# A change to a kernel

A Trainium2 kernel in raw Bass. Each change is traced through the code before it is run; then its result is given, and at the end why.

## The inputs

From the reference program:

~~~python
kernel_name = 'mk_seq_preln_d1_jaxref_r8_bb5e73'
~~~

The reference program's inputs, by name, type and shape:

~~~text
L0_attn_x: float32 [4, 1024, 128]
L0_attn_Wp: float32 [128, 128]
L0_attn_bp: float32 [128]
L0_attn_Wq: float32 [128, 128]
L0_attn_bq: float32 [128]
L0_attn_Wk: float32 [128, 128]
L0_attn_bk: float32 [128]
L0_attn_Wv: float32 [128, 128]
L0_attn_bv: float32 [128]
L0_attn_Wo: float32 [128, 128]
L0_attn_bo: float32 [128]
L0_ffn_shared_w1: float32 [512, 128]
L0_ffn_shared_b1: float32 [512]
L0_ffn_shared_w2: float32 [128, 512]
L0_ffn_shared_b2: float32 [128]
L0_ffn_router_w: float32 [8, 128]
L0_ffn_router_b: float32 [8]
L0_ffn_spec_w1: float32 [8, 512, 128]
L0_ffn_spec_b1: float32 [8, 512]
L0_ffn_spec_w2: float32 [8, 128, 512]
L0_ffn_spec_b2: float32 [8, 128]
~~~

## The kernel

This version passes the check below. Parts that the changes do not touch are left out, as marked.

~~~python
import concourse.bass as bass
from concourse import mybir
from contextlib import ExitStack
P = 128
BATCHES, SEQ, D = 4, 1024, 128
TOKENS = BATCHES * SEQ
HEADS = 16
HEAD_DIM = D // HEADS
NEIGH = 3
FF = 512
FC = FF // P
EXPERTS = 8
EPS = 1e-5
TB = SEQ // P
TILES = TOKENS // P
GROUPS = P // HEADS
GT = SEQ // GROUPS
SLOT = 512
SJ = SLOT // P
# ... lines 20 to 22 left out
ROW = D + 2
SLOT_TILES = 2 * TOKENS // SLOT + EXPERTS - 1
PAD_TOKEN = 4 * TOKENS
SH_TILES = TOKENS // SLOT
def preln_local_attention_moe(nc, x, wp, bp, wqkv_t, bqkv, wo_t, bo, sw1_t, sb1, sw2_t, sb2, rw_t, rb,
# ... lines 28 to 35 left out
    yg = nc.dram_tensor("expert_outputs", (2 * TOKENS, D), fp32, kind="Internal").ap()
    with ExitStack() as ctx:
        def sb(name, shape, dt=fp32):
            return ctx.enter_context(nc.sbuf_tensor(name, shape, dt))
        def sem(name):
            return ctx.enter_context(nc.semaphore(name))
        bank = [ctx.enter_context(nc.psum_tensor(f"bank{i}", [P, 512], fp32)) for i in range(8)]
        ident = sb("ident", [P, P])
        score_mask = sb("score_mask", [P, 2 * P - HEADS])
        expand = sb("expand", [P, GROUPS, P], fp32r)
        before = sb("before", [P, P], bf16)
        ones_bf = sb("ones_bf", [P, P], bf16)
# ... lines 48 to 53 stand in the diff
        wcomb = sb("wcomb", [P, 3 * D])
        bp_sb = sb("bp_sb", [P, 1])
        bqkv_sb = sb("bqkv_sb", [P, 3])
        bcomb = sb("bcomb", [P, 3])
# ... lines 58 to 62 left out
        rb_bc = sb("rb_bc", [P, EXPERTS])
        x_all = sb("x_all", [P, TILES, D])
        rows = [sb(f"rows{i}", [P, TB, ROW]) for i in range(2)]
        xt_hi = sb("xt_hi", [P, TOKENS], fp32r)
        xt_lo = sb("xt_lo", [P, TOKENS], fp32r)
        gate1 = sb("gate1", [P, TILES])
        gate2 = sb("gate2", [P, TILES])
        pos1 = sb("pos1", [P, TILES], int32)
        pos2 = sb("pos2", [P, TILES], int32)
        w_all = sb("w_all", [P, EXPERTS, 4, FF], fp32r)
        b_all = sb("b_all", [P, EXPERTS, FC + 1])
# ... lines 74 to 80 stand in the diff
        stage = [xt_hi[:, i * 4 * FF:(i + 1) * 4 * FF].rearrange("p (w f) -> p w f", w=4) for i in range(2)]
        xs_hi = [xt_lo[:, i * 2 * SLOT:(i * 2 + 1) * SLOT] for i in range(2)]
        xs_lo = [xt_lo[:, (i * 2 + 1) * SLOT:(i + 1) * 2 * SLOT] for i in range(2)]
        ARENA = 2 * SEQ + NEIGH * 512 + 3 * (SEQ + 2) + NEIGH * SEQ
        arena = sb("arena", [P, ARENA])
        at = [0]
        def piece(n):
            at[0] += n
            assert at[0] <= ARENA
            return arena[:, at[0] - n:at[0]]
        xn = piece(TB * D).rearrange("p (t d) -> p t d", d=D)
        xnt = piece(SEQ)
        piece(NEIGH * 512 - SEQ)
        weighted = arena[:, TB * D:TB * D + NEIGH * 512].rearrange("p (n t) -> p n t", n=NEIGH)
        q_sb = piece(SEQ)
        k_sb = piece(SEQ + 2)
        v_sb = [piece(SEQ + 2) for _ in range(2)]
        prod = piece(NEIGH * SEQ).rearrange("p (n t) -> p n t", n=NEIGH)
        expand_raw = prod[:, 0, :]
        at[0] = 0
        h_sb = piece(FC * SLOT).rearrange("p (c t) -> p c t", c=FC)
        yt = [piece(SLOT) for _ in range(2)]
        y_sb = [piece(SLOT).rearrange("p (j d) -> p j d", j=SJ) for _ in range(2)]
        xs = [piece(SJ * ROW).rearrange("p (j d) -> p j d", j=SJ) for _ in range(2)]
# ... lines 105 to 112 stand in the diff
        shift = sb("shift", [P, TILES])
        st2 = sb("st2", [P, TB, 6])
# ... lines 115 to 123 left out
        lg = sb("lg", [P, TB, EXPERTS])
        cand = sb("cand", [P, TB, EXPERTS])
        sel1 = sb("sel1", [P, TB, EXPERTS])
        sel2 = sb("sel2", [P, TB, EXPERTS])
        either = sb("either", [P, TB, EXPERTS], bf16)
# ... lines 129 to 136 stand in the diff
        n_tiles = sb("n_tiles", [P, EXPERTS])
        ends = sb("ends", [P, 4, 4 + EXPERTS])
# ... lines 139 to 143 left out
        slot_row = sb("slot_row", [P, SLOT_TILES], int32)
        slot_w = sb("slot_w", [P, SLOT_TILES], int32)
# ... lines 146 to 158 stand in the diff
        pool_step, dve_step, act_step = sem("pool_step"), sem("dve_step"), sem("act_step")
        comb_ready = sem("comb_ready")
# ... lines 161 to 164 left out
        proj_ready = sem("proj_ready")
        proj_out = sem("proj_out")
# ... lines 167 to 173 left out
        weighted_v = sem("weighted_v")
# ... lines 175 to 181 left out
        xt_hi_done, xt_lo_done = sem("xt_hi_done"), sem("xt_lo_done")
# ... lines 183 to 186 left out
        gap_ready, gap_exp = sem("gap_ready"), sem("gap_exp")
        routed = sem("routed")
# ... lines 189 to 195 stand in the diff
            def __init__(self, name):
                self.rows_in = [sem(f"{name}_rows_in{i}") for i in range(2)]
                self.w_in = [[sem(f"{name}_w{layer}_in{i}") for i in range(2)] for layer in (1, 2)]
                self.tin = sem(f"{name}_tin")
                self.xs_hi = sem(f"{name}_xs_hi")
                self.xs_lo = sem(f"{name}_xs_lo")
# ... lines 202 to 212 left out
        sh, ex = Phase("sh"), Phase("ex")
# ... lines 214 to 216 left out
            def link(ins):
                n[0] += 1
                ins.then_inc(signal, 1)
                eng.wait_ge(signal, n[0])
            return link
        def wait(eng, signal, value):
            if not isinstance(value, int) or value > 0:
                eng.wait_ge(signal, value)
# ... lines 225 to 229 left out
        def pipeline(eng, tiles, ahead, behind, step):
            first, last = behind + behind % 2, tiles - 1 - ahead
            if (last - first) % 2 == 0:
                last -= 1
            for i in range(-ahead, first):
                step(eng, i, i % 2, i // 2)
            steady(eng, first, last, step)
            for i in range(last + 1, tiles + behind):
                step(eng, i, i % 2, i // 2)
# ... lines 239 to 245 stand in the diff
                e = None
            else:
                e = (n - 2) // 2
                src, dst = (ew1_t, ew2_t)[n % 2][e], w_all[:, e]
            dst = sw[:, :, :] if e is None else w_all[:, e, :, :]
            return src, dst[:, 2 * (n % 2), :], dst[:, 2 * (n % 2) + 1, :]
        @block.sync
        def _(sp):
            for b in range(BATCHES):
# ... lines 255 to 267 stand in the diff
                row = sp.value_load(pad_at[0:1, e:e + 1], min_val=e * REGION, max_val=e * REGION + TOKENS)
                sp.dma_start(xg[bass.ds(row, SLOT), :].rearrange("(j p) c -> p j c", p=P),
# ... lines 270 to 272 left out
            sp.wait_ge(pad_out, 16 * (EXPERTS + 1))
# ... lines 274 to 280 stand in the diff
                    k = i + 2
                    wait(sp, ex.tin, k - 1)
                    wait(sp, ex.idx, k - 1)
                    row = sp.value_load(slot_row[0:1, bass.ds(k, 1)], min_val=0, max_val=PAD_ROW)
                    sp.dma_start(xs[par], xg[bass.ds(row, SLOT), :].rearrange("(j p) c -> p j c", p=P))\
                        .then_inc(ex.rows_in[par], 16)
                if runs(i, -1, SLOT_TILES):
                    k = i + 1
                    e = sp.value_load(slot_w[0:1, bass.ds(k, 1)], min_val=0, max_val=EXPERTS - 1)
                    for layer, used in enumerate((ex.up, ex.down)):
                        wait(sp, used, FC * (k - 1))
                        sp.dma_start(stage[1 - par][:, 2 * layer:2 * layer + 2, :].bitcast(fp32),
                                     w_all[:, bass.ds(e, 1), 2 * layer:2 * layer + 2, :]
                                     .rearrange("p a w f -> p (a w) f").bitcast(fp32))\
                            .then_inc(ex.w_in[layer][1 - par], 16)
            pipeline(sp, SLOT_TILES, 2, 0, load_tile)
# ... lines 297 to 310 stand in the diff
            link = chain(pool, pool_step)
            g = nc.gpsimd
            link(g.memset(ident[:, :], 0.0))
            link(g.affine_select(out=ident[:, :], in_=ident[:, :], compare_op=ALU.not_equal, fill=1.0,
                                 base=0, pattern=[[-1, P]], channel_multiplier=1))
            link(g.memset(half_neg[:, :], -0.5))
            def add_bo(b):
                pool.wait_ge(norm1, b + 1)
                pool.wait_ge(w_in, W_LOADS)
# ... lines 320 to 329 stand in the diff
                link(g.tensor_scalar_add(rstd[:, cols], mv[:, cols, 1], EPS))
                g.tensor_tensor(rstd[:, cols], rstd[:, cols], half_neg[:, cols], ALU.pow).then_inc(pow1, 1)
            scale1(0)
            link(g.memset(score_mask[:, :], 1.0))
            link(g.affine_select(out=score_mask[:, :], in_=score_mask[:, :], compare_op=ALU.is_ge, fill=0.0,
                                 base=HEAD_DIM * (P - HEADS), pattern=[[-HEAD_DIM, 2 * P - HEADS]],
# ... lines 336 to 357 left out
            pieces = iter(range(WEIGHT_PIECES))
            for b in range(BATCHES + 2):
# ... lines 360 to 366 stand in the diff
                        pool.wait_ge(scattered[c - 2], 16 * 2 * TB)
                    link(g.iota(rows[c % 2][:, :, D:D + 1], pattern=[[2 * P, TB], [0, 1]], base=2 * c * SEQ,
                                channel_multiplier=2, allow_small_or_imprecise_dtypes=True))
                    pool.wait_ge(norm2, c + 1)
                    pool.wait_ge(routed, c + 1)
# ... lines 372 to 398 left out
        def _(act):
# ... lines 400 to 413 left out
            def transposed2(act, a, c):
                if 0 <= c < BATCHES:
                    for j in range(2):
                        act.wait_ge(t2_ready, 2 * c + j + 1)
                        a.activation(xt_hi[:, c * SEQ + j * 512:c * SEQ + (j + 1) * 512], bank[5 + j][:, :],
                                     ACT.Copy).then_inc(xt_hi_done, 1)
            def probs_high(act, a, c):
                if 0 <= c < BATCHES:
# ... lines 422 to 431 stand in the diff
                                        bias=sh[:, src_tile + t:src_tile + t + 1],
                                        scale=r[:, src_tile + t:src_tile + t + 1])
                last.then_inc(done, 1)
            def norm1_batch(b):
# ... lines 436 to 486 stand in the diff
                    act.wait_ge(act_step, c + 1)
                    a.activation(newton[:, :], newton[:, :], ACT.Exp, scale=-0.5).then_inc(rough2, 1)
                    act.wait_ge(shift2_done, c + 1)
                    if c >= 2:
# ... lines 491 to 499 stand in the diff
                    a.activation(xs_hi[1 - par], bank[TIN][:, :], ACT.Copy).then_inc(ph.xs_hi, 1)
                if runs(i, 0, tiles):
# ... lines 502 to 527 stand in the diff
            link = chain(dve, dve_step)
            def stats(b, buf, out_mv, done):
                for t in range(TB):
                    last = v.bn_stats(buf[:, t, :], x_all[:, b * TB + t, :])
# ... lines 532 to 555 left out
            v.tensor_tensor(rw_lo[:, :], rw_sb[:, :], rw_hi[:, :].bitcast(fp32), ALU.subtract).then_inc(rw_split, 1)
            dve.wait_ge(const_ready, 1)
            for b in range(1, BATCHES):
                shift1(b)
# ... lines 560 to 566 stand in the diff
                dve.wait_ge(exps, c + 1)
                link(v.tensor_reduce(inv[:, :], soft[:, :, :].rearrange("p n t -> p t n"), X, ALU.add))
                link(v.reciprocal(inv[:, :], inv[:, :]))
                v.tensor_tensor(soft[:, :, :], soft[:, :, :], inv[:, :].unsqueeze(1).to_broadcast([P, NEIGH, GT]),
                                ALU.mult).then_inc(probs, 1)
# ... lines 572 to 574 left out
            def products(b):
                dve.wait_ge(proj_out, 8 * b + 8)
                dve.wait_ge(halo, b + 1)
                wait(dve, scores, b)
                for n in range(NEIGH):
                    v.tensor_tensor(prod[:, n, :], q_sb, k_sb[:, n:n + SEQ], ALU.mult).then_inc(prod_done, 1)
# ... lines 581 to 588 left out
            def residual(c):
                dve.wait_ge(bo_added, c + 1)
                for j in range(2):
                    dve.wait_ge(y_ready, 2 * c + j + 1)
                    part = x_all[:, c * TB + 4 * j:c * TB + 4 * j + 4, :]
                    v.tensor_tensor(part, bank[5 + j][:, :].rearrange("p (t d) -> p t d", d=D), part, ALU.add)\
                        .then_inc(resid, 1)
                dve.wait_ge(resid, 2 * (c + 1))
# ... lines 597 to 602 stand in the diff
                link(v.tensor_scalar(rstd2[:, :], rstd2[:, :], -0.5, 1.5, ALU.mult, ALU.add))
                link(v.tensor_tensor(rstd2[:, :], rstd2[:, :], newton[:, :], ALU.mult))
                v.scalar_tensor_tensor(shift2[:, :], mv2[:, :, 0], -1.0, rstd2[:, :], ALU.mult, ALU.mult)\
                    .then_inc(shift2_done, 1)
            def transposed2(c):
                for j in range(2):
                    dve.wait_ge(xt_hi_done, 2 * c + j + 1)
                    cols = slice(c * SEQ + j * 512, c * SEQ + (j + 1) * 512)
                    v.tensor_tensor(xt_lo[:, cols], bank[5 + j][:, :], xt_hi[:, cols].bitcast(fp32), ALU.subtract)\
                        .then_inc(xt_lo_done, 1)
            over = lambda m: m[:, :].unsqueeze(2).to_broadcast([P, TB, EXPERTS])
# ... lines 614 to 621 stand in the diff
                    link(v.tensor_tensor(cand[:, :, :], cand[:, :, :], by_expert(rank_weight), ALU.mult))
                    link(v.tensor_reduce(km[:, :], cand[:, :, :], X, ALU.max))
                    link(v.tensor_tensor(sel[:, :, :], cand[:, :, :], over(km), ALU.is_equal))
                    if sel is sel1:
                        if c >= 2:
                            dve.wait_ge(scattered[c - 2], 16 * 2 * TB)
# ... lines 628 to 666 stand in the diff
            link(v.tensor_single_scalar(n_int[:, :], n_int[:, :], SLOT.bit_length() - 1, ALU.arith_shift_right))
# ... lines 668 to 683 left out
            dve.wait_ge(bias_in, 16 * 3)
            link(v.tensor_tensor(passed, region_start[:, :].unsqueeze(1).to_broadcast(of),
                                 row_of[:, :].unsqueeze(2).to_broadcast(of), ALU.is_equal))
            for part in range(FC + 1):
# ... lines 688 to 695 stand in the diff
                                           slot_expert[:, bass.ds(k, 1)], xs[kpar][:, :, D],
                                           ALU.is_equal, ALU.add).then_inc(ph.idx, 1)
                    dve.wait_ge(ph.xs_hi, k + 1)
                    v.tensor_tensor(xs_lo[kpar], bank[TIN][:, :], xs_hi[kpar].bitcast(fp32),
                                    ALU.subtract).then_inc(ph.xs_lo, 1)
                if runs(i, 0, tiles):
                    for c in range(FC):
                        dve.wait_ge(ph.gelu, FC * i + c + 1)
                        wait(dve, ph.down, FC * (i - 1) + c + 1)
                        v.tensor_copy(h_hi[:, c, :], h_sb[:, c, :]).then_inc(ph.h_hi, 1)
# ... lines 706 to 726 stand in the diff
                ins.then_inc(summed, 1)
        @block.tensor
        def _(pe):
            m = nc.tensor
            pe.wait_ge(w_in, W_LOADS)
            m.matmul(bank[0][:, 0:3 * D], wp_sb[:, :], wqkv_sb[:, :], start=True, stop=True)
            for i in range(3):
                last = m.matmul(bank[1][:, i:i + 1], wqkv_sb[:, i * D:(i + 1) * D], bp_sb[:, :], start=True, stop=True)
            last.then_inc(comb_ready, 1)
            pe.wait_ge(comb_w, 1)
            pe.wait_ge(comb_b, 1)
            def project(b, uses):
# ... lines 739 to 744 stand in the diff
                        for t in range(4):
                            last = m.transpose(to[:, t * D:(t + 1) * D], xn[:, 4 * j + t, :], ident[:, :])
                    else:
                        if j == 2:
                            pe.wait_ge(proj_out, 8 * b + 2)
                        w = (j - 2) // 2
                        last = m.matmul(to[:, :], wcomb[:, w * D:(w + 1) * D], xnt[:, (j % 2) * 512:(j % 2 + 1) * 512],
                                        start=True, stop=True)
                    last.then_inc(proj_ready, 1)
            def score(b):
                pe.wait_ge(prod_done, NEIGH * (b + 1))
                wait(pe, shifted, b)
# ... lines 757 to 763 stand in the diff
                pe.wait_ge(probs_lo, c + 1)
                for n in range(NEIGH):
                    use = (2 * c + half) * NEIGH + n
                    wait(pe, weighted_v, use - 1)
                    for k in range(4):
                        to = bank[3 + use % 2][:, k * GT:(k + 1) * GT]
                        mask = expand[:, 4 * half + k, :]
                        m.matmul(to, mask, p_hi[:, n, :], start=True, stop=False)
                        last = m.matmul(to, mask, p_lo[:, n, :], start=False, stop=True)
                    last.then_inc(spread, 1)
            def out_project(c, half):
                pe.wait_ge(weighted_v, (2 * c + half + 1) * NEIGH)
                wait(pe, xt_lo_done, 2 * (c - 1) + half + 1 if c else 0)
                for t in range(4):
                    for n in range(NEIGH):
                        last = m.matmul(bank[5 + half][:, t * D:(t + 1) * D], weighted[:, n, t * P:(t + 1) * P],
                                        wo_sb[:, :], start=(n == 0), stop=(n == NEIGH - 1))
                last.then_inc(y_ready, 1)
            def transpose2(c):
                pe.wait_ge(norm2, c + 1)
                pe.wait_ge(resid, 2 * (c + 1))
                for j in range(2):
                    for t in range(4):
                        last = m.transpose(bank[5 + j][:, t * D:(t + 1) * D], rows[c % 2][:, 4 * j + t, 0:D], ident[:, :])
                    last.then_inc(t2_ready, 1)
            def router(c):
                pe.wait_ge(xt_lo_done, 2 * (c + 1))
                pe.wait_ge(rw_split, 1)
# ... lines 792 to 832 stand in the diff
                    for j in range(SJ):
# ... lines 834 to 844 stand in the diff
                        m.matmul(bank[c][:, :], w_hi, hi, start=True, stop=False)
                        m.matmul(bank[c][:, :], w_hi, lo, start=False, stop=False)
                        m.matmul(bank[c][:, :], w_lo, hi, start=False, stop=True).then_inc(ph.up, 1)
                if runs(i, 2, tiles):
                    pe.wait_ge(ph.yt, i - 1)
                    wait(pe, ph.y, i - 2)
                    for j in range(SJ):
                        last = m.transpose(bank[TOUT][:, j * P:(j + 1) * P], yt[par][:, j * P:(j + 1) * P], ident[:, :])
# ... lines 853 to 861 stand in the diff
                        w_hi, w_lo = w[:, 2, c * P:(c + 1) * P], w[:, 3, c * P:(c + 1) * P]
                        m.matmul(bank[DOWN][:, :], w_hi, h_hi[:, c, :], start=(c == 0), stop=False)
# ... lines 864 to 878 stand in the diff
    import concourse.bacc as bacc
# ... lines 880 to 910 left out
~~~

## The check

Each version is built for the chip and then run in the instruction-level simulator with its race detector on. The run must end, and the outputs must be finite and agree with the reference within bounds. A version can fail by a data race, a semaphore race, a deadlock, NaN or inf, wrong values, a read of memory that it has not written, or a refusal by the build. The simulator fills memory that was never written with NaN and refuses most reads of bytes that still belong to an earlier tile. The race detector takes semaphore waits and drains, with what follows from them, as order. Queue order serves between TensorE's matmuls and transposes, except in the row-tile case below; on another engine it does not order a compute instruction's write after an earlier compute instruction's read, whatever the distance. It also counts as data races, when nothing orders them, two engines on one PSUM bank and 32-partition quadrant, reads included; two matmuls from different row tiles of one tiling mode into one bank and quadrant; and two Pool instructions in which different Q7 cores both read or both write the same 16 partitions, the cores being counted from each operand's start partition. A wait on an engine's compute instruction covers its earlier compute instructions. Most reads of SBUF or PSUM bytes last written under another tensor's name are refused, padding included.

## Change 1, to the kernel above

~~~diff
--- before.py
+++ after.py
@@ -48,6 +48,7 @@
         rank_weight = sb("rank_weight", [P, EXPERTS])
         region_start = sb("region_start", [P, EXPERTS])
         half_neg = sb("half_neg", [P, TILES])
+        gap = sb("gap", [P, TILES])
         slot_no = sb("slot_no", [P, SLOT_TILES])
         wp_sb = sb("wp_sb", [P, D])
         wqkv_sb = sb("wqkv_sb", [P, 3 * D])
@@ -74,7 +75,7 @@
         b_tile = sb("b_tile", [P, SLOT_TILES, FC + 1])
         sb1_sb = sb("sb1_sb", [P, FC])
         sb2_sb = sb("sb2_sb", [P, 1])
-        w_raw = sb("w_raw", [P, FF])
+        raw = [sb(f"raw{i}", [P, FF]) for i in range(2)]
         sw = sb("sw", [P, 4, FF], fp32r)
         h_hi = sb("h_hi", [P, FC, SLOT], fp32r)
         h_lo = sb("h_lo", [P, FC, SLOT], fp32r)
@@ -105,8 +106,8 @@
         pad_rows = piece(SJ * ROW).rearrange("p (j d) -> p j d", j=SJ)
         passed = piece(SLOT_TILES * EXPERTS).rearrange("p (s e) -> p s e", e=EXPERTS)
         passed_n = piece(SLOT_TILES * EXPERTS).rearrange("p (s e) -> p s e", e=EXPERTS)
-        at[0] -= SJ * ROW + 2 * SLOT_TILES * EXPERTS
-        y_back = [piece(2 * 4 * D).rearrange("p (t kd) -> p t kd", t=4) for _ in range(2)]
+        at[0] = 0
+        y_back = [piece(2 * 4 * D).rearrange("p (t kd) -> p t kd", t=4) for _ in range(TILES // 4)]
         st = sb("st", [P, TB, 6])
         mv = sb("mv", [P, TILES, 2])
         rstd = sb("rstd", [P, TILES])
@@ -129,8 +130,6 @@
         m1 = sb("m1", [P, TB])
         m2 = sb("m2", [P, TB])
         km = sb("km", [P, TB])
-        eg = sb("eg", [P, TB])
-        gap = sb("gap", [P, TB])
         slot_at = sb("slot_at", [P, TB, EXPERTS])
         base = sb("base", [P, EXPERTS])
         n_int = sb("n_int", [P, EXPERTS], int32)
@@ -146,13 +145,18 @@
         y_rows = sb("y_rows", [P, SJ * SLOT_TILES], int32)
         y_row = [sb(f"y_row{i}", [P, SJ], int32) for i in range(2)]
         TIN, DOWN, TOUT = 4, 5, 6
+        SH_OUT = 7
+        scores_at = bank[2][:, 0:NEIGH * GT]
+        ranks_at = bank[2][:, NEIGH * GT:NEIGH * GT + TB * EXPERTS].rearrange("p (t e) -> p t e", e=EXPERTS)
+        logits_at = bank[2][:, NEIGH * GT + TB * EXPERTS:].rearrange("p (t e) -> p t e", e=EXPERTS)
+        counts_at = logits_at[:, 0, :]
         W_LOADS = 16 * 8
         out_view = lambda g: out.rearrange("b s d -> (b s) d")[g * 4 * P:(g + 1) * 4 * P, :].rearrange(
             "(t p) d -> p t d", p=P)
         x_in = [sem(f"x_in{b}") for b in range(BATCHES)]
         w_in = sem("w_in")
         bias_in = sem("bias_in")
-        raw_in = sem("raw_in")
+        raw_in = [sem(f"raw_in{i}") for i in range(2)]
         raw_hi = sem("raw_hi")
         raw_lo = sem("raw_lo")
         const_ready = sem("const_ready")
@@ -189,7 +193,7 @@
         scattered = [sem(f"scattered{c}") for c in range(BATCHES)]
         tables = sem("tables")
         pad_out = sem("pad_out")
-        y_in = [sem(f"y_in{i}") for i in range(2)]
+        y_in = [sem(f"y_in{i}") for i in range(TILES // 4)]
         summed = sem("summed")
         out_done = sem("out_done")
         class Phase:
@@ -239,7 +243,9 @@
         def runs(i, back, tiles):
             return not isinstance(i, int) or 0 <= i - back < tiles
         WEIGHT_PIECES = 2 * (EXPERTS + 1)
-        PIECES_AT = [3] * (BATCHES + 2)
+        PIECES_AT = [9, 9] + [0] * BATCHES
+        def shared_tiles(b):
+            return range((b - 2) * SEQ // SLOT, (b - 1) * SEQ // SLOT) if b >= 2 else ()
         def raw_piece(n):
             if n < 2:
                 src, dst = (sw1_t, sw2_t)[n], sw
@@ -255,13 +261,13 @@
                 sp.dma_start(x_all[:, b * TB:(b + 1) * TB, :],
                              x[b].rearrange("(t p) d -> p t d", p=P)).then_inc(x_in[b], 16)
             for n in range(WEIGHT_PIECES):
-                wait(sp, raw_lo, n)
+                wait(sp, raw_lo, n - 1)
                 src = raw_piece(n)[0]
                 if n % 2:
-                    sp.dma_start(w_raw[:, :].rearrange("p (c d) -> p c d", c=FC),
-                                 src.rearrange("(c p) d -> p c d", p=P)).then_inc(raw_in, 16)
+                    sp.dma_start(raw[n % 2][:, :].rearrange("p (c d) -> p c d", c=FC),
+                                 src.rearrange("(c p) d -> p c d", p=P)).then_inc(raw_in[n % 2], 16)
                 else:
-                    sp.dma_start(w_raw[:, :], src).then_inc(raw_in, 16)
+                    sp.dma_start(raw[n % 2][:, :], src).then_inc(raw_in[n % 2], 16)
             sp.wait_ge(tables, 1)
             sp.wait_ge(pad_ready, 1)
             for e in range(EXPERTS):
@@ -274,7 +280,6 @@
             for c in range(BATCHES):
                 sp.wait_ge(scattered[c], 16 * 2 * TB)
             sp.wait_ge(raw_lo, WEIGHT_PIECES)
-            sp.wait_ge(raw_hi, WEIGHT_PIECES)
             sp.wait_ge(sh.up, FC * SH_TILES)
             def load_tile(sp, i, par, half):
                 if runs(i, -2, SLOT_TILES):
@@ -297,14 +302,11 @@
             for par in range(2):
                 sp.wait_ge(ex.y_out[par], 16 * SJ * ((SLOT_TILES + 1 - par) // 2))
             for g in range(TILES // 4):
-                wait(sp, summed, g - 1)
-                sp.dma_start(y_back[g % 2], yg[g * 8 * P:(g + 1) * 8 * P, :]
-                             .rearrange("(t p k) d -> p t (k d)", p=P, k=2)).then_inc(y_in[g % 2], 16)
-                if g >= 1:
-                    sp.wait_ge(summed, g)
-                    sp.dma_start(out_view(g - 1), x_all[:, (g - 1) * 4:g * 4, :]).then_inc(out_done, 16)
-            sp.wait_ge(summed, TILES // 4)
-            sp.dma_start(out_view(TILES // 4 - 1), x_all[:, TILES - 4:TILES, :]).then_inc(out_done, 16)
+                sp.dma_start(y_back[g], yg[g * 8 * P:(g + 1) * 8 * P, :]
+                             .rearrange("(t p k) d -> p t (k d)", p=P, k=2)).then_inc(y_in[g], 16)
+            for g in range(TILES // 4):
+                sp.wait_ge(summed, g + 1)
+                sp.dma_start(out_view(g), x_all[:, g * 4:(g + 1) * 4, :]).then_inc(out_done, 16)
             sp.wait_ge(out_done, 16 * (TILES // 4))
         @block.gpsimd
         def _(pool):
@@ -320,10 +322,12 @@
                 xb = x_all[:, b * TB:(b + 1) * TB, :]
                 g.tensor_tensor(xb, xb, bo_bc[:, :].unsqueeze(1).to_broadcast([P, TB, D]), ALU.add)\
                     .then_inc(bo_added, 1)
-            def weight_lo(n):
+            def split_weights(n):
                 _, hi, lo = raw_piece(n)
+                pool.wait_ge(raw_in[n % 2], 16 * (n // 2 + 1))
+                g.tensor_copy(hi, raw[n % 2][:, :]).then_inc(raw_hi, 1)
                 pool.wait_ge(raw_hi, n + 1)
-                g.tensor_tensor(lo, w_raw[:, :], hi.bitcast(fp32), ALU.subtract).then_inc(raw_lo, 1)
+                g.tensor_tensor(lo, raw[n % 2][:, :], hi.bitcast(fp32), ALU.subtract).then_inc(raw_lo, 1)
             def scale1(b):
                 cols = slice(b * TB, (b + 1) * TB)
                 pool.wait_ge(stat1, b + 1)
@@ -360,7 +364,7 @@
                 if b < BATCHES:
                     add_bo(b)
                 for _ in range(PIECES_AT[b]):
-                    weight_lo(next(pieces))
+                    split_weights(next(pieces))
                 if b >= 2:
                     c = b - 2
                     if c >= 2:
@@ -422,10 +426,6 @@
                     act.wait_ge(probs, c + 1)
                     wait(act, spread, 2 * NEIGH * c)
                     a.activation(p_hi[:, :, :], soft[:, :, :], ACT.Copy).then_inc(probs_hi, 1)
-            def weight_hi(n):
-                _, hi, _ = raw_piece(n)
-                act.wait_ge(raw_in, 16 * (n + 1))
-                a.activation(hi, w_raw[:, :], ACT.Copy).then_inc(raw_hi, 1)
             def norm(b, src_tile, r, sh, dst, done):
                 for t in range(TB):
                     last = a.activation(dst[:, t, 0:D], x_all[:, b * TB + t, :], ACT.Identity,
@@ -436,51 +436,61 @@
                 wait(act, proj_ready, 8 * (b - 1) + 2 if b else 0)
                 act.wait_ge(shift1_done, b + 1)
                 norm(b, b * TB, rstd, shift, xn, norm1)
-            pieces = iter(range(WEIGHT_PIECES))
+            def shared_gelu(i):
+                for c in range(FC):
+                    n = FC * i + c
+                    act.wait_ge(sh.up, n + 1)
+                    wait(act, sh.h_lo, n - 1)
+                    if c == 0:
+                        act.wait_ge(raw_lo, WEIGHT_PIECES)
+                        wait(act, sh.tout, i)
+                    a.activation(raw[n % 2][:, :], bank[n % 2][:, :], ACT.Gelu_apprx_tanh,
+                                 bias=sb1_sb[:, c:c + 1]).then_inc(sh.gelu, 1)
+            def shared_out(i):
+                act.wait_ge(sh.down, FC * (i + 1))
+                a.activation(raw[0][:, :], bank[SH_OUT][:, :], ACT.Identity, bias=sb2_sb[:, 0:1]).then_inc(sh.yt, 1)
+            act.wait_ge(bias_in, 16 * 3)
             norm1_batch(0)
-            use = 0
             for b in range(BATCHES + 2):
                 c = b - 1
                 if 0 <= c < BATCHES:
                     act.wait_ge(shifted, c + 1)
                     a.activation(soft[:, :, :], soft[:, :, :], ACT.Exp).then_inc(exps, 1)
-                if b < BATCHES:
-                    targets = [(xnt, None)] * 2 + [(q_sb, 0)] * 2 + [(k_sb[:, 1:], 1)] * 2 + [(v_sb[b % 2][:, 1:], 2)] * 2
-                else:
-                    targets = []
+                targets = ((xnt, None), (xnt, None), (q_sb, 0), (q_sb, 0), (k_sb[:, 1:], 1), (k_sb[:, 1:], 1),
+                           (v_sb[b % 2][:, 1:], 2), (v_sb[b % 2][:, 1:], 2))
                 for j, (dst, which) in enumerate(targets):
+                    if j == 6:
+                        probs_high(act, a, c)
+                        wait(act, weighted_v, 2 * NEIGH * (b - 1))
+                    if b >= BATCHES:
+                        continue
                     if j == 0:
                         wait(act, y_ready, 2 * (b - 1))
                     if j == 2:
-                        transposed2(act, a, b - 2)
-                        probs_high(act, a, b - 1)
                         wait(act, prod_done, NEIGH * b)
-                    if j == 6:
-                        wait(act, weighted_v, 2 * NEIGH * (b - 1))
-                    act.wait_ge(proj_ready, use + 1)
+                    act.wait_ge(proj_ready, 8 * b + j + 1)
                     dst = dst[:, (j % 2) * 512:(j % 2 + 1) * 512]
                     if which is None:
-                        a.activation(dst, bank[use % 2][:, :], ACT.Copy).then_inc(proj_out, 1)
+                        a.activation(dst, bank[j % 2][:, :], ACT.Copy).then_inc(proj_out, 1)
                     else:
-                        a.activation(dst, bank[use % 2][:, :], ACT.Identity, bias=bcomb[:, which:which + 1],
+                        a.activation(dst, bank[j % 2][:, :], ACT.Identity, bias=bcomb[:, which:which + 1],
                                      scale=SCALE if which == 0 else 1.0).then_inc(proj_out, 1)
-                    use += 1
                 if b < BATCHES:
-                    act.wait_ge(proj_out, use)
+                    act.wait_ge(proj_out, 8 * (b + 1))
                     for buf in (k_sb, v_sb[b % 2]):
                         a.activation(buf[:, 0:1], buf[:, SEQ:SEQ + 1], ACT.Copy)
                         last = a.activation(buf[:, SEQ + 1:SEQ + 2], buf[:, 1:2], ACT.Copy)
                     last.then_inc(halo, 1)
-                else:
-                    transposed2(act, a, b - 2)
-                    probs_high(act, a, b - 1)
+                transposed2(act, a, b - 2)
+                for i in shared_tiles(b)[:1]:
+                    shared_gelu(i)
                 if b + 1 < BATCHES:
                     norm1_batch(b + 1)
-                for _ in range(PIECES_AT[b]):
-                    weight_hi(next(pieces))
-                if b >= 2:
-                    act.wait_ge(gap_ready, b - 1)
-                    a.activation(eg[:, :], gap[:, :], ACT.Exp).then_inc(gap_exp, 1)
+                for i in shared_tiles(b)[:1]:
+                    shared_out(i)
+                for i in shared_tiles(b)[1:]:
+                    shared_gelu(i)
+                    shared_out(i)
                 if 0 <= c < BATCHES:
                     act.wait_ge(var2, c + 1)
                     a.activation(newton[:, :], rstd2[:, :], ACT.Ln).then_inc(act_step, 1)
@@ -491,9 +501,11 @@
                         act.wait_ge(scattered[c - 2], 16 * 2 * TB)
                         act.wait_ge(t2_ready, 2 * (c - 1))
                     norm(c, 0, rstd2, shift2, rows[c % 2], norm2)
-            act.wait_ge(bias_in, 16 * 3)
-            def ffn_act(act, i, par, half, ph, tiles, b1_of, b2_of):
-                if ph is ex and runs(i, -1, tiles):
+            act.wait_ge(gap_ready, BATCHES)
+            a.activation(gap[:, :], gap[:, :], ACT.Exp).then_inc(gap_exp, 1)
+            def slot_act(act, i, par, half):
+                ph, tiles = ex, SLOT_TILES
+                if runs(i, -1, tiles):
                     k = i + 1
                     act.wait_ge(ph.tin, k + 1)
                     wait(act, ph.up, FC * (k - 1))
@@ -502,26 +514,22 @@
                     for c in range(FC):
                         act.wait_ge(ph.up, FC * i + c + 1)
                         wait(act, ph.h_lo, FC * (i - 1) + c + 1)
-                        a.activation(h_sb[:, c, :], bank[c][:, :], ACT.Gelu_apprx_tanh, bias=b1_of(i, c))\
+                        a.activation(h_sb[:, c, :], bank[c][:, :], ACT.Gelu_apprx_tanh, bias=b_tile[:, bass.ds(i, 1), c:c + 1].rearrange("p a b -> p (a b)"))\
                             .then_inc(ph.gelu, 1)
                 if runs(i, 1, tiles):
                     k = i - 1
                     act.wait_ge(ph.down, FC * i)
                     wait(act, ph.tout, k - 1)
-                    a.activation(yt[1 - par], bank[DOWN][:, :], ACT.Identity, bias=b2_of(k)).then_inc(ph.yt, 1)
-                if ph is ex and runs(i, 2, tiles):
+                    a.activation(yt[1 - par], bank[DOWN][:, :], ACT.Identity,
+                                 bias=b_tile[:, bass.ds(k, 1), FC:FC + 1].rearrange("p a b -> p (a b)")).then_inc(ph.yt, 1)
+                if runs(i, 2, tiles):
                     k = i - 2
                     act.wait_ge(ph.tout, k + 1)
                     wait(act, ph.y_out[par], (half - 1) * 16 * SJ)
                     a.activation(y_sb[par], bank[TOUT][:, :].rearrange("p (j d) -> p j d", j=SJ), ACT.Copy)\
                         .then_inc(ph.y, 1)
-            pipeline(act, SH_TILES, 0, 2, lambda act, i, par, half: ffn_act(
-                act, i, par, half, sh, SH_TILES, lambda i, c: sb1_sb[:, c:c + 1], lambda k: sb2_sb[:, 0:1]))
             act.wait_ge(tables, 1)
-            pipeline(act, SLOT_TILES, 1, 2, lambda act, i, par, half: ffn_act(
-                act, i, par, half, ex, SLOT_TILES,
-                lambda i, c: b_tile[:, bass.ds(i, 1), c:c + 1].rearrange("p a b -> p (a b)"),
-                lambda k: b_tile[:, bass.ds(k, 1), FC:FC + 1].rearrange("p a b -> p (a b)")))
+            pipeline(act, SLOT_TILES, 1, 2, slot_act)
         @block.vector
         def _(dve):
             v = nc.vector
@@ -560,7 +568,7 @@
             def softmax(c):
                 dve.wait_ge(scores, c + 1)
                 wait(dve, probs_lo, c)
-                s = bank[2][:, 0:NEIGH * GT].rearrange("p (n t) -> p n t", n=NEIGH)
+                s = scores_at.rearrange("p (n t) -> p n t", n=NEIGH)
                 link(v.tensor_reduce(top[:, :], s.rearrange("p n t -> p t n"), X, ALU.max))
                 v.tensor_tensor(soft[:, :, :], s, top[:, :].unsqueeze(1).to_broadcast([P, NEIGH, GT]),
                                 ALU.subtract).then_inc(shifted, 1)
@@ -597,6 +605,7 @@
                 wait(dve, norm2, c)
                 stats(c, st2, mv2, None)
                 v.tensor_scalar(rstd2[:, :], mv2[:, :, 1], EPS, None, ALU.add).then_inc(var2, 1)
+            def scale2(c):
                 dve.wait_ge(rough2, c + 1)
                 link(v.tensor_tensor(rstd2[:, :], rstd2[:, :], newton[:, :], ALU.mult))
                 link(v.tensor_tensor(rstd2[:, :], rstd2[:, :], newton[:, :], ALU.mult))
@@ -614,8 +623,7 @@
             by_expert = lambda m: m[:, :].unsqueeze(1).to_broadcast([P, TB, EXPERTS])
             def choose(c):
                 dve.wait_ge(logits, c + 1)
-                link(v.tensor_tensor(lg[:, :, :], bank[7][:, 0:TB * EXPERTS].rearrange("p (t e) -> p t e", e=EXPERTS),
-                                     by_expert(rb_bc), ALU.add))
+                link(v.tensor_tensor(lg[:, :, :], logits_at, by_expert(rb_bc), ALU.add))
                 for best, sel in ((m1, sel1), (m2, sel2)):
                     link(v.tensor_reduce(best[:, :], lg[:, :, :], X, ALU.max))
                     link(v.tensor_tensor(cand[:, :, :], lg[:, :, :], over(best), ALU.is_ge))
@@ -628,39 +636,63 @@
                         link(v.tensor_scalar(rows[c % 2][:, :, D + 1], km[:, :], -1.0, float(EXPERTS), ALU.mult, ALU.add))
                         link(v.scalar_tensor_tensor(lg[:, :, :], sel1[:, :, :], -3.0e38, lg[:, :, :], ALU.mult, ALU.add))
                 v.tensor_tensor(either[:, :, :], sel1[:, :, :], sel2[:, :, :], ALU.add).then_inc(chosen, 1)
-                v.tensor_tensor(gap[:, :], m2[:, :], m1[:, :], ALU.subtract).then_inc(gap_ready, 1)
+                v.tensor_tensor(gap[:, c * TB:(c + 1) * TB], m2[:, :], m1[:, :], ALU.subtract).then_inc(gap_ready, 1)
             def place(c):
                 tiles = slice(c * TB, (c + 1) * TB)
-                dve.wait_ge(gap_exp, c + 1)
-                link(v.tensor_scalar(gate2[:, tiles], eg[:, :], 1.0, None, ALU.add))
-                link(v.reciprocal(gate1[:, tiles], gate2[:, tiles]))
-                link(v.tensor_tensor(gate2[:, tiles], gate1[:, tiles], eg[:, :], ALU.mult))
                 dve.wait_ge(ranks, c + 1)
-                link(v.tensor_tensor(slot_at[:, :, :], bank[7][:, 64:64 + TB * EXPERTS].rearrange("p (t e) -> p t e", e=EXPERTS),
-                                     by_expert(base), ALU.add))
-                link(v.tensor_tensor(base[:, :], bank[7][:, 128:128 + EXPERTS], base[:, :], ALU.add))
+                link(v.tensor_tensor(slot_at[:, :, :], ranks_at, by_expert(base), ALU.add))
+                link(v.tensor_tensor(base[:, :], counts_at, base[:, :], ALU.add))
                 link(v.tensor_tensor(sel1[:, :, :], sel1[:, :, :], slot_at[:, :, :], ALU.mult))
                 link(v.tensor_tensor(sel2[:, :, :], sel2[:, :, :], slot_at[:, :, :], ALU.mult))
                 with nc.allow_low_precision(reason="row numbers are small integers"):
                     link(v.tensor_reduce(pos1[:, tiles], sel1[:, :, :], X, ALU.add))
                     v.tensor_reduce(pos2[:, tiles], sel2[:, :, :], X, ALU.add).then_inc(routed, 1)
                 dve.wait_ge(routed, c + 1)
-            for b in range(BATCHES + 2):
+            def shared_split(i):
+                for c in range(FC):
+                    n = FC * i + c
+                    dve.wait_ge(sh.gelu, n + 1)
+                    wait(dve, sh.down, n - FC + 1)
+                    v.tensor_copy(h_hi[:, c, :], raw[n % 2][:, :]).then_inc(sh.h_hi, 1)
+                    dve.wait_ge(sh.h_hi, n + 1)
+                    v.tensor_tensor(h_lo[:, c, :], raw[n % 2][:, :], h_hi[:, c, :].bitcast(fp32),
+                                    ALU.subtract).then_inc(sh.h_lo, 1)
+            def shared_add(i):
+                dve.wait_ge(sh.tout, i + 1)
+                part = x_all[:, i * SJ:(i + 1) * SJ, :]
+                v.tensor_tensor(part, bank[SH_OUT][:, :].rearrange("p (j d) -> p j d", j=SJ), part,
+                                ALU.add).then_inc(sh.y, 1)
+            for b in range(BATCHES + 3):
                 if 1 <= b <= BATCHES:
                     softmax(b - 1)
+                for i in shared_tiles(b - 1)[1:]:
+                    shared_add(i)
+                if b == BATCHES + 2:
+                    break
+                if b < BATCHES:
+                    products(b)
                 if b >= 2:
                     transposed2(b - 2)
-                if b < BATCHES:
-                    products(b)
                 if 1 <= b <= BATCHES:
                     weigh(b - 1, 0)
                 if b >= 2:
                     choose(b - 2)
+                    place(b - 2)
+                for i in shared_tiles(b)[:1]:
+                    shared_split(i)
                 if 1 <= b <= BATCHES:
                     weigh(b - 1, 1)
                     residual(b - 1)
-                if b >= 2:
-                    place(b - 2)
+                for i in shared_tiles(b)[1:]:
+                    shared_split(i)
+                for i in shared_tiles(b)[:1]:
+                    shared_add(i)
+                if 1 <= b <= BATCHES:
+                    scale2(b - 1)
+            dve.wait_ge(gap_exp, 1)
+            link(v.tensor_scalar(gate2[:, :], gap[:, :], 1.0, None, ALU.add))
+            link(v.reciprocal(gate1[:, :], gate2[:, :]))
+            v.tensor_tensor(gate2[:, :], gate1[:, :], gap[:, :], ALU.mult)
             link(v.tensor_copy(pad_at[:, :], base[:, :]))
             link(v.tensor_tensor(n_tiles[:, :], base[:, :], region_start[:, :], ALU.subtract))
             link(v.tensor_scalar(n_int[:, :], n_tiles[:, :], float(SLOT - 1), None, ALU.add))
@@ -688,8 +720,9 @@
                 link(v.tensor_tensor(passed_n, passed, b_all[:, :, part].unsqueeze(1).to_broadcast(of), ALU.mult))
                 link(v.tensor_reduce(b_tile[:, :, part], passed_n, X, ALU.add))
             v.tensor_scalar(slot_w[:, :], slot_expert[:, :], float(EXPERTS - 1), None, ALU.min).then_inc(tables, 1)
-            def ffn_dve(dve, i, par, half, ph, tiles):
-                if ph is ex and runs(i, -1, tiles):
+            def slot_dve(dve, i, par, half):
+                ph, tiles = ex, SLOT_TILES
+                if runs(i, -1, tiles):
                     k, kpar = i + 1, 1 - par
                     dve.wait_ge(ph.rows_in[kpar], (half + par + 1) * 16)
                     v.scalar_tensor_tensor(y_rows[:, bass.ds(k * SJ, SJ)], xs[kpar][:, :, D + 1],
@@ -706,21 +739,13 @@
                         dve.wait_ge(ph.h_hi, FC * i + c + 1)
                         v.tensor_tensor(h_lo[:, c, :], h_sb[:, c, :], h_hi[:, c, :].bitcast(fp32),
                                         ALU.subtract).then_inc(ph.h_lo, 1)
-                if ph is sh and runs(i, 2, tiles):
-                    k = i - 2
-                    dve.wait_ge(ph.tout, k + 1)
-                    part = x_all[:, bass.ds(k * SJ, SJ), :]
-                    v.tensor_tensor(part, bank[TOUT][:, :].rearrange("p (j d) -> p j d", j=SJ), part,
-                                    ALU.add).then_inc(ph.y, 1)
-            pipeline(dve, SH_TILES, 0, 2, lambda dve, i, par, half: ffn_dve(dve, i, par, half, sh, SH_TILES))
-            pipeline(dve, SLOT_TILES, 1, 2, lambda dve, i, par, half: ffn_dve(dve, i, par, half, ex, SLOT_TILES))
-            dve.wait_ge(sh.y, SH_TILES)
+            pipeline(dve, SLOT_TILES, 1, 2, slot_dve)
             for g in range(TILES // 4):
-                dve.wait_ge(y_in[g % 2], 16 * (g // 2 + 1))
+                dve.wait_ge(y_in[g], 16)
                 for k, gate in enumerate((gate2, gate1)):
                     for t in range(4):
                         tile = g * 4 + t
-                        ins = v.scalar_tensor_tensor(x_all[:, tile, :], y_back[g % 2][:, t, k * D:(k + 1) * D], gate[:, tile:tile + 1],
+                        ins = v.scalar_tensor_tensor(x_all[:, tile, :], y_back[g][:, t, k * D:(k + 1) * D], gate[:, tile:tile + 1],
                                                      x_all[:, tile, :], ALU.mult, ALU.add)
                     if k == 0:
                         link(ins)
@@ -739,6 +764,7 @@
                 for j in uses:
                     use = 8 * b + j
                     wait(pe, proj_out, use - 1)
+                    wait(pe, sh.gelu, FC * sum(len(shared_tiles(o)) for o in range(b)) if j < 2 else 0)
                     to = bank[use % 2]
                     if j < 2:
                         pe.wait_ge(norm1, b + 1)
@@ -757,7 +783,7 @@
                 for n in range(NEIGH):
                     for grp in range(GROUPS):
                         off = P - HEADS - HEADS * grp
-                        last = m.matmul(bank[2][:, n * GT:(n + 1) * GT], score_mask[:, off:off + P],
+                        last = m.matmul(scores_at[:, n * GT:(n + 1) * GT], score_mask[:, off:off + P],
                                         prod[:, n, grp * GT:(grp + 1) * GT], start=(grp == 0), stop=(grp == GROUPS - 1))
                 last.then_inc(scores, 1)
             def spread_probs(c, half):
@@ -792,41 +818,81 @@
                 wait(pe, routed, c)
                 for t in range(TB):
                     cols = slice((c * TB + t) * P, (c * TB + t + 1) * P)
-                    to = bank[7][:, t * EXPERTS:(t + 1) * EXPERTS]
+                    to = logits_at[:, t, :]
                     m.matmul(to, xt_hi[:, cols], rw_hi[:, :], start=True, stop=False)
                     m.matmul(to, xt_hi[:, cols], rw_lo[:, :], start=False, stop=False)
                     last = m.matmul(to, xt_lo[:, cols], rw_hi[:, :], start=False, stop=True)
                 last.then_inc(logits, 1)
             def rank(c):
                 pe.wait_ge(chosen, c + 1)
-                to = bank[7][:, 64:64 + TB * EXPERTS].rearrange("p (t e) -> p t e", e=EXPERTS)
+                to = ranks_at
                 m.matmul(to, before[:, :], either[:, :, :], start=True, stop=False, skip_group_check=True)
                 for back in range(1, TB):
                     m.matmul(to[:, back:, :], ones_bf[:, :], either[:, 0:TB - back, :], start=False,
                              stop=(back == TB - 1), skip_group_check=True)
                 for t in range(TB):
-                    last = m.matmul(bank[7][:, 128:128 + EXPERTS], ones_bf[:, :], either[:, t, :],
+                    last = m.matmul(counts_at, ones_bf[:, :], either[:, t, :],
                                     start=(t == 0), stop=(t == TB - 1), skip_group_check=True)
                 last.then_inc(ranks, 1)
+            def shared_up(i):
+                pe.wait_ge(xt_lo_done, i + 1)
+                if i == 0:
+                    pe.wait_ge(raw_lo, 2)
+                b = i * SLOT // SEQ + 2
+                pe.wait_ge(proj_out, 8 * min(b + 1, BATCHES))
+                cols = slice(i * SLOT, (i + 1) * SLOT)
+                for c in range(FC):
+                    n = FC * i + c
+                    wait(pe, sh.gelu, n - 1)
+                    to, w = bank[n % 2][:, :], sw[:, :, c * P:(c + 1) * P]
+                    m.matmul(to, w[:, 0, :], xt_hi[:, cols], start=True, stop=False)
+                    m.matmul(to, w[:, 0, :], xt_lo[:, cols], start=False, stop=False)
+                    m.matmul(to, w[:, 1, :], xt_hi[:, cols], start=False, stop=True).then_inc(sh.up, 1)
+            def shared_down(i):
+                wait(pe, sh.y, i)
+                for c in range(FC):
+                    pe.wait_ge(sh.h_lo, FC * i + c + 1)
+                    to, w = bank[SH_OUT][:, :], sw[:, :, c * P:(c + 1) * P]
+                    m.matmul(to, w[:, 2, :], h_hi[:, c, :], start=(c == 0), stop=False)
+                    m.matmul(to, w[:, 2, :], h_lo[:, c, :], start=False, stop=False)
+                    m.matmul(to, w[:, 3, :], h_hi[:, c, :], start=False, stop=(c == FC - 1)).then_inc(sh.down, 1)
+            def shared_back(i):
+                pe.wait_ge(sh.yt, i + 1)
+                for j in range(SJ):
+                    last = m.transpose(bank[SH_OUT][:, j * P:(j + 1) * P], raw[0][:, j * P:(j + 1) * P], ident[:, :])
+                last.then_inc(sh.tout, 1)
             for b in range(BATCHES + 2):
+                attends = 1 <= b <= BATCHES
                 if b < BATCHES:
-                    project(b, range(2))
+                    project(b, range(8))
                 if b >= 2:
                     transpose2(b - 2)
-                if b < BATCHES:
-                    project(b, range(2, 8))
+                if attends:
+                    spread_probs(b - 1, 0)
                 if b >= 2:
                     router(b - 2)
-                if 1 <= b <= BATCHES:
-                    for half in range(2):
-                        spread_probs(b - 1, half)
-                        out_project(b - 1, half)
+                for i in shared_tiles(b)[:1]:
+                    shared_up(i)
                 if b >= 2:
                     rank(b - 2)
+                if attends:
+                    out_project(b - 1, 0)
+                    spread_probs(b - 1, 1)
+                for i in shared_tiles(b)[:1]:
+                    shared_down(i)
+                if attends:
+                    out_project(b - 1, 1)
+                for i in shared_tiles(b)[1:]:
+                    shared_back(i - 1)
+                    shared_up(i)
+                    shared_down(i)
                 if b < BATCHES:
                     score(b)
-            def ffn_pe(pe, i, par, half, ph, tiles, w_of, hi_of, lo_of):
-                if ph is ex and runs(i, -1, tiles):
+                for i in shared_tiles(b)[1:]:
+                    shared_back(i)
+            def slot_pe(pe, i, par, half):
+                ph, tiles = ex, SLOT_TILES
+                if runs(i, -1, tiles):
                     k, kpar = i + 1, 1 - par
                     pe.wait_ge(ph.rows_in[kpar], (half + par + 1) * 16)
                     wait(pe, ph.xs_lo, k)
@@ -834,11 +900,9 @@
                         last = m.transpose(bank[TIN][:, j * P:(j + 1) * P], xs[kpar][:, j, 0:D], ident[:, :])
                     last.then_inc(ph.tin, 1)
                 if runs(i, 0, tiles):
-                    w = w_of(par)
-                    if ph is ex:
-                        pe.wait_ge(ph.w_in[0][par], (half + 1) * 16)
-                        pe.wait_ge(ph.xs_lo, i + 1)
-                    hi, lo = hi_of(i, par), lo_of(i, par)
+                    w, hi, lo = stage[par], xs_hi[par], xs_lo[par]
+                    pe.wait_ge(ph.w_in[0][par], (half + 1) * 16)
+                    pe.wait_ge(ph.xs_lo, i + 1)
                     for c in range(FC):
                         wait(pe, ph.gelu, FC * (i - 1) + c + 1)
                         w_hi, w_lo = w[:, 0, c * P:(c + 1) * P], w[:, 1, c * P:(c + 1) * P]
@@ -853,9 +917,8 @@
                     last.then_inc(ph.tout, 1)
                 if runs(i, 1, tiles):
                     k = i - 1
-                    w = w_of(1 - par)
-                    if ph is ex:
-                        pe.wait_ge(ph.w_in[1][1 - par], (half + par) * 16)
+                    w = stage[1 - par]
+                    pe.wait_ge(ph.w_in[1][1 - par], (half + par) * 16)
                     wait(pe, ph.yt, k)
                     for c in range(FC):
                         pe.wait_ge(ph.h_lo, FC * k + c + 1)
@@ -864,15 +927,7 @@
                         m.matmul(bank[DOWN][:, :], w_hi, h_lo[:, c, :], start=False, stop=False)
                         m.matmul(bank[DOWN][:, :], w_lo, h_hi[:, c, :], start=False, stop=(c == FC - 1))\
                             .then_inc(ph.down, 1)
-            pe.wait_ge(raw_hi, 2)
-            pe.wait_ge(raw_lo, 2)
-            pe.wait_ge(routed, BATCHES)
-            pipeline(pe, SH_TILES, 0, 2, lambda pe, i, par, half: ffn_pe(
-                pe, i, par, half, sh, SH_TILES, lambda par: sw,
-                lambda i, par: xt_hi[:, bass.ds(i * SLOT, SLOT)], lambda i, par: xt_lo[:, bass.ds(i * SLOT, SLOT)]))
-            pipeline(pe, SLOT_TILES, 1, 2, lambda pe, i, par, half: ffn_pe(
-                pe, i, par, half, ex, SLOT_TILES, lambda par: stage[par],
-                lambda i, par: xs_hi[par], lambda i, par: xs_lo[par]))
+            pipeline(pe, SLOT_TILES, 1, 2, slot_pe)
     return nc
 def kernel(**inputs):
     import numpy as np
~~~

### Trace

1. The hunks in order:
- `gap` grows to `[P, TILES]`. `eg` goes.
- `w_raw` becomes `raw[0..1]`, with `raw_in[0..1]`.
- `y_back` becomes 8 pieces from arena offset 0, with 8 `y_in`.
- `SH_OUT = 7`. Scores, ranks, logits and counts all sit in bank 2.
- `PIECES_AT = [9, 9, 0...]`. Pool does both halves of the weight split.
- SP loads raw two deep and reads back all `y_back` pieces before the outputs.
- ACT, DVE and PE interleave the shared FFN with the batches over banks 0, 1 and 7 and `raw`. Gates are computed once at the end.
- The expert functions are specialised, and `dve.wait_ge(sh.y, SH_TILES)` and `pe.wait_ge(routed, BATCHES)` go.

2. Sizes. Bank 2 columns: scores 0..383, ranks 384..447, logits 448..511, with counts on 448..455, so 512 fp32 in all. Arena: 2048+1536+3078+3072 = 9734 words, and `y_back` needs 8192. Growth outside the arena is 2048 bytes for `raw` plus 64 net for `gap`/`eg`. A sum with unseen declarations estimated: `w_all` 65536, arena 38936, xt pair 32768, x_all 16384, h pair 16384, rows 8320, sw 8192, raw 4096 make 190616, and the smaller tensors bring it to roughly 212400 against about 212,800. It appears to fit, narrowly. Some declarations are left out, so this remains a risk, not a finding.

3. Weight split. n=0 and n=1 load at once. n=2 waits `raw_lo` 1, which follows both Pool reads of `raw[0]`. n=17 waits 16. Pool waits `16 * (n // 2 + 1)` on the parity semaphore, and load n+2 is issued only after piece n is consumed, so no mixed increments arise. The subtraction waits `raw_hi`. SP's removed `raw_hi` wait is covered by `raw_lo` 18. Nine and nine is 18 pieces, all before Pool's iteration 2. All operands are SBUF, which is legal for Pool.

4. Does bank 2 collide? At b=2, `score(1)` ran earlier and `softmax(1)` reads it. PE passes `spread_probs(1, 0)`, waiting `probs_lo` 2, before `router(0)`. `choose(0)` reads logits and then raises `chosen`, for which `rank(0)` waits before counts overwrite logit tile 0. `place(0)` reads ranks and counts. `score(2)` follows `out_project(1, 1)`, whose `weighted_v` wait names DVE work after `place(0)`. At b=5, `router(3)` waits `routed` 3, and `softmax(3)` is older. Each `start=True` clears the bank's bits, as the Trainium skill's PSUM page says, but every group here finishes before the next begins, so no partial sum is lost.

5. Banks 0 and 1. `shared_up(0)` waits `proj_out` 24, so ACT has read all projections of b=2. Matmul n waits `sh.gelu` n-1: n=2 waits 1, n=7 waits 6. `project(3)` waits 8 gelus for j=0, and `project(2)` waits 0. b=4 and b=5 tiles wait `proj_out` 32. Closed.

6. Bank 7. `shared_down(i)` waits `sh.y` i, ACT reads after `sh.down` 4(i+1), `shared_back` waits `sh.yt`, and DVE reads after `sh.tout`. Each handover has a wait.

7. `raw` as gelu buffer. Gelu n writes `raw[n % 2]` after `sh.h_lo` n-1, so split n-2 has finished. `shared_out` writes `raw[0]` after all four downs, hence after all splits. The next tile's c=0 waits `sh.tout` i, so PE has read `raw[0]`. Tile 0 waits `raw_lo` 18, so Pool is finished. Clean.

8. Can b=2 lock? ACT reaches `probs_high(1)` at j=6. Its earlier projections need only `products(1)` and PE's `project(2)`, both free. DVE then passes softmax, `products(2)`, transposes, `choose(0)`, `place(0)`, `shared_split(0)`. The split needs gelu and `shared_up(0)`, and `shared_up(0)` precedes `rank` and `shared_down` on PE's queue. PE `shared_down(1)` needs `sh.y` 1, from `shared_add(0)`. DVE reaches it after `shared_split(1)`, which needs `shared_up(1)`, already issued ahead of `shared_down(1)`. ACT `shared_out(1)` precedes Ln for `var2`. DVE raises `var2` in residual and waits `rough2` only in `scale2`, after `shared_add(0)`. Had `scale2` stayed in residual, it would cycle; the split avoids that.

9. Last trips. At b=5 there is no score, and PE ends with `shared_back(7)`. DVE's extra trip b=6 runs `shared_add(7)` and breaks. Counts: `sh.tout` 8, `sh.y` 8. ACT then waits `gap_ready` 4 and exponentiates in place. DVE waits `gap_exp` 1. No cycle.

10. Pool progress. `add_bo(3)` waits `norm1` 4, which follows ACT `shared_gelu(0)`, which needs `raw_lo` 18 from Pool iteration 1. `scattered[c-2]` waits look back far enough. ACT's `bias_in` wait moves to the front. The bias DMA issue is left out, so its place is unconfirmed.

11. Arena overlays. `weighted` overlaps `xnt`. `weigh(b-1, 0)` still follows `products(b)`, which waits `proj_out` 8b+8, so PE has read `xnt`. ACT rewrites `xnt` after `y_ready`. For `v_sb[b % 2]` the j=6 wait `2 * NEIGH * (b - 1)` covers `weigh(b-2)`. `probs_high` waits `spread`.

12. Does `y_back` overwrite live bytes? It covers `h_sb`, `yt`, `y_sb`, `xs`, `pad_rows`, `passed` and `passed_n`, and the earlier attention buffers up to part of `prod`. SP first waits every `ex.y_out`, which follows h_lo, down, yt, tout and y of all 23 tiles, and also waited `pad_out` and `tables`. Every reader is finished. All belong to tensor `arena`, so the names agree.

13. The removed `sh.y` wait on DVE: the final sums read `x_all` written by `shared_add(7)` on DVE. The VectorE page warns that its queue does not make read-after-write safe. `link(v.tensor_scalar(gate2...))` comes later and waits for a later DVE instruction, which covers the add. Closed.

14. `x_all` write-after-read: `shared_add` of batch c follows `sh.tout`, after `transpose2(c)`, which waited `norm2` c+1, so ACT's reads are over. `stats` reads are followed by links. In `scale2`, `rough2` follows `var2`, ordering the `rstd2` read.

15. Entry to the expert phase. PE's `routed` wait is dropped; for bank 2, expert matmuls wait `ex.xs_lo` 1 from DVE, after `place(3)`. Bank 4 was freed by `weighted_v`, banks 5 and 6 by `xt_lo_done` 8. `stage` writes wait `sh.up` 32. `h_hi` is rewritten after DVE saw `sh.tout` 8, hence after all shared downs.

16. Weighing: no fault is found. The riskiest new access is `score(b)` writing bank 2 beside `place(b-2)`, closed by `pe.wait_ge(weighted_v, (2 * c + half + 1) * NEIGH)` in `out_project`. Remaining doubts are the narrow SBUF total and the unseen bias load. The forecast is that the version passes.

Verdict before the run: it passes the check (chance of passing: 85 in 100).

### Result

The version passed the check.

## Why change 1 passed

A near version deadlocked:

~~~text
DeadlockException: Deadlock detected!
simulate(): machine quiescent with 26 timeline(s) still parked — deadlock:
  core 0 I-1068: parked on SemWait { wait: SyncWait { sync_type: semaphore, id: 183, ant_name: Some("sh_tout"), wait_mode: sem_ge_imm, wait_value: Some(1), wait_reg: None }, receive_overhead_ns: 8 }
  core 0 I-1776: parked on SemWait { wait: SyncWait { sync_type: semaphore, id: 178, ant_name: Some("sh_gelu"), wait_mode: sem_ge_imm, wait_value: Some(5), wait_reg: None }, receive_overhead_ns: 11 }
[cut]
~~~

From that version to this one:

~~~diff
--- before.py
+++ after.py
@@ -884,6 +884,6 @@
                     out_project(b - 1, 1)
                 for i in shared_tiles(b)[1:]:
+                    shared_back(i - 1)
                     shared_up(i)
-                    shared_back(i - 1)
                     shared_down(i)
                 if b < BATCHES:
~~~

The easiest place to break was the order of PE's calls between two shared tiles. `shared_gelu(1)` reuses `raw[0]`, so at c=0 ACT does `wait(act, sh.tout, i)` with i=1. That increment comes only from PE's `shared_back(0)`. PE's `shared_up(1)` has two PSUM banks, so n=4 and n=5 pass on the four gelus of tile 0, and n=6 does `wait(pe, sh.gelu, n - 1)`, that is 5.

The passing order puts `shared_back(i - 1)` ahead of `shared_up(i)`. The transpose needs only `sh.yt` 1, which ACT raises in `shared_out(0)` before entering `shared_gelu(1)`. ACT is then released, gelu 5 arrives and n=6 proceeds.

The near version swaps those two lines. PE stops at n=6 for gelu 5, ACT waits for `sh.tout` 1, and `shared_back(0)` stands behind PE's stopped wait. The message shows a wait for `sh_tout` to reach 1 and a wait for `sh_gelu` to reach 5. It names no engine: the first is likely ACT, since DVE's `shared_split(1)` comes before its `shared_add(0)`. The second may be PE's n=6 or DVE's split n=4, which also waits 5.

The deciding rule comes from the code, and the message agrees: a wait must not stand ahead, in its own queue, of the instruction its release needs.

On a chip. No chip run of this version is shown, and a pass in the simulator leaves that open.

The trace in hindsight. The forecast was right, with the decisive order missing. Step 7 names the `sh.tout` i wait and step 8 walks b=2 for cycles, but neither says that `shared_back(0)` must precede `shared_up(1)`.

False, step 8: "Its earlier projections need only `products(1)` and PE's `project(2)`". At b=2, j=0 also waits `y_ready` 2, raised by `out_project(0, 1)`; that was met in PE's iteration 1, so no cycle follows.

Step 2's total of 212400 rested on declarations left out, and step 10 left the bias load open. The pass settles for the check that the tensors fit and that the bias wait is met. Step 8's remark that `scale2` inside `residual` would cycle is not run.

To carry over. When a pipelined stage reuses a scratch buffer freed by a later PE step, check that this step is queued ahead of the PE waits that depend on the buffer's next fill, and count how many matmuls the PSUM banks let through first.
